# A change to a kernel

A Trainium2 kernel in raw Bass. Each change is traced through the code before it is run; then its result is given, and at the end why.

## The inputs

From the reference program:

~~~python
kernel_name = 'mk_seq_postln_d1_jaxref_r4_f06ab0'
_drawn_inputs = setup_inputs
def setup_inputs(seed: int=0):
    np.random.seed(seed)
    _w = jnp.asarray
    def _L0_attn_setup():
        import jax, jax.numpy as jnp
        import numpy as np
        D_MODEL = 256
        D_STATE = 128
        BATCH = 16
        SEQ = 512
        LN_EPS = 1e-05
        key = jax.random.key(seed)
        ks = jax.random.split(key, 4)
        x = jax.random.normal(ks[0], (BATCH, SEQ, D_MODEL), dtype=jnp.float32)
        A = jax.random.normal(ks[1], (D_STATE, D_STATE), dtype=jnp.float32) * 0.01
        B = jax.random.normal(ks[2], (D_STATE, D_MODEL), dtype=jnp.float32) * 0.01
        C = jax.random.normal(ks[3], (D_MODEL, D_STATE), dtype=jnp.float32) * 0.01
        D = jnp.ones((D_MODEL,), dtype=jnp.float32)
        gamma = jnp.ones((D_MODEL,), dtype=jnp.float32)
        beta = jnp.zeros((D_MODEL,), dtype=jnp.float32)
        return {'x': x, 'A': A, 'B': B, 'C': C, 'D': D, 'gamma': gamma, 'beta': beta}
    _L0_attn_in = _L0_attn_setup()
    def _L0_ffn_setup():
        import jax, jax.numpy as jnp
        import numpy as np
        B, S, H = (2, 1024, 256)
        I = 128
        E = 8
        TOPK = 2
        NGROUP = 2
        TOPK_GROUP = 1
        ROUTED_SCALE = 1.0
        def _silu(x):
            return x * jax.nn.sigmoid(x)
        key = jax.random.key(seed)
        ks = jax.random.split(key, 9)
        def w(k, shape, s=0.05):
            return jax.random.normal(k, shape, dtype=jnp.float32) * s
        return {'hidden_states': jax.random.normal(ks[0], (B, S, H), dtype=jnp.float32), 'router_weight': w(ks[1], (E, H)), 'correction_bias': w(ks[2], (E,)), 'w_gate': w(ks[3], (E, H, I)), 'w_up': w(ks[4], (E, H, I)), 'w_down': w(ks[5], (E, I, H)), 'sw_gate': w(ks[6], (H, I)), 'sw_up': w(ks[7], (H, I)), 'sw_down': w(ks[8], (I, H))}
    _L0_ffn_in = _L0_ffn_setup()
    _d = {'L0_attn_x': _L0_attn_in['x'], 'L0_attn_A': _L0_attn_in['A'], 'L0_attn_B': _L0_attn_in['B'], 'L0_attn_C': _L0_attn_in['C'], 'L0_attn_D': _L0_attn_in['D'], 'L0_attn_gamma': _L0_attn_in['gamma'], 'L0_attn_beta': _L0_attn_in['beta'], 'L0_ffn_router_weight': _L0_ffn_in['router_weight'], 'L0_ffn_correction_bias': _L0_ffn_in['correction_bias'], 'L0_ffn_w_gate': _L0_ffn_in['w_gate'], 'L0_ffn_w_up': _L0_ffn_in['w_up'], 'L0_ffn_w_down': _L0_ffn_in['w_down'], 'L0_ffn_sw_gate': _L0_ffn_in['sw_gate'], 'L0_ffn_sw_up': _L0_ffn_in['sw_up'], 'L0_ffn_sw_down': _L0_ffn_in['sw_down']}
    _x0 = _d['L0_attn_x']
    _d['L0_attn_x'] = jax.random.normal(jax.random.fold_in(jax.random.key(seed), 1), (2, 2048, 256), dtype=_x0.dtype)
    del _x0
    return _d
def setup_inputs(seed=0):
    import zlib
    import numpy as np
    out = dict(_drawn_inputs(seed))
    spreads = {'L0_attn_D': (1.0, 0.2), 'L0_attn_gamma': (1.0, 0.2), 'L0_attn_beta': (0.0, 0.1)}
    factors = {'L0_attn_A': 8.0, 'L0_attn_B': 6.224, 'L0_attn_C': 5.965}
    for name, (base, spread) in spreads.items():
        noise = np.random.default_rng([zlib.crc32(name.encode()), seed]).standard_normal(out[name].shape)
        drawn = base * np.exp(spread * noise) if base else spread * noise
        out[name] = jnp.asarray(drawn.astype(out[name].dtype))
    for name, factor in factors.items():
        out[name] = (out[name] * factor).astype(out[name].dtype)
    return out
~~~

## The kernel

This version passes the check below. Parts that the changes do not touch are left out, as marked.

~~~python
from contextlib import ExitStack
import concourse.bass as bass
from concourse import mybir
ALU = mybir.AluOpType
ACT = mybir.ActivationFunctionType
F32 = mybir.dt.float32
F16 = mybir.dt.float16
I32 = mybir.dt.int32
AX_X = mybir.AxisListType.X
RMAX = bass.bass_isa.ReduceOp.max
P = 128
LN_EPS = 1e-5
MET = 2.0 ** -20
def ssm_moe_kernel(nc, x, A, B, C, D, gamma, beta, router_weight, correction_bias,
                   w_gate, w_up, w_down, sw_gate, sw_up, sw_down, comb_dram, out):
    NB, S, DM = x.shape
    NS = A.shape[0]
    E, _, I = w_gate.shape
    KT = DM // P
    L = NB * S // P
    NCH = P // NB
    WARM = 4
    T4 = 4
    G = L // T4
    GT = T4 * P
    E1 = E + 1
    EPG = E // 2
    assert NS == P and I == P and DM == 2 * P and L % (2 * T4) == 0
    XS = 2.0 ** 11
    WTOP = 14
    with ExitStack() as ctx:
        def sb(name, shape, dt=F32):
            return ctx.enter_context(nc.sbuf_tensor(name, shape, dt))
        def sem(name):
            return ctx.enter_context(nc.semaphore(name))
        xres = sb("xres", [P, L, DM])
        xskip = sb("xskip", [P, L, DM])
        xT = sb("xT", [P, KT, L, P])
        states = sb("states", [P, L, P])
# ... lines 40 to 48 left out
        B_sb = sb("B_sb", [P, DM])
        C_sb = sb("C_sb", [P, KT, NS])
        rw_sb = sb("rw_sb", [E, DM])
        AT = sb("AT", [P, NS])
        BT = sb("BT", [P, KT, NS])
        CT = sb("CT", [P, KT, P])
        rwT = sb("rwT", [P, KT, E])
        rw16 = sb("rw16", [P, 2, KT, E], F16)
        D_bc = sb("D_bc", [P, DM])
        gamma_bc = sb("gamma_bc", [P, DM])
        beta_bc = sb("beta_bc", [P, DM])
        cbias_bc = sb("cbias_bc", [P, E])
        wg = sb("wg", [P, E1, KT, I])
        wu = sb("wu", [P, E1, KT, I])
        wd = sb("wd", [P, E1, DM])
        wg16 = sb("wg16", [P, 2, E1, KT, I], F16)
        wu16 = sb("wu16", [P, 2, E1, KT, I], F16)
        wd16 = sb("wd16", [P, 2, E1, DM], F16)
        wmax = sb("wmax", [P, 4])
        wmax_all = sb("wmax_all", [P, 4])
        wpow = sb("wpow", [P, 4])
        wscale = sb("wscale", [P, 4])
        g_un = sb("g_un", [P, 1])
        u_un = sb("u_un", [P, 1])
        l_un = sb("l_un", [P, 1])
        y_un = sb("y_un", [P, 2])
        late = xT[:, :, :, :].rearrange("p k l c -> p (k l c)")
        sg, gu, h = (late[:, i * 2 * GT:(i + 1) * 2 * GT].rearrange("p (b t) -> p b t", b=2) for i in range(3))
        gstates = late[:, 6 * GT:7 * GT].rearrange("p (t c) -> p t c", t=T4)
        comb_all = late[:, 7 * GT:(7 + E) * GT].rearrange("p (e t) -> p e t", e=E)
        x2 = wg[:, :, :, :].rearrange("p e k i -> p (e k i)")[:, 0:2 * T4 * DM].rearrange("p (a t d) -> p a t d", a=2, t=T4)
        y1 = wu[:, :, :, :].rearrange("p e k i -> p (e k i)")[:, 0:T4 * DM].rearrange("p (t d) -> p t d", t=T4)
        z2 = wd[:, :, :].rearrange("p e d -> p (e d)")[:, 0:T4 * DM].rearrange("p (t d) -> p t d", t=T4)
        st = sb("st", [P, 3, T4, 6])
        mv = sb("mv", [P, 3, T4, 2])
# ... lines 84 to 99 left out
        bank = [ctx.enter_context(nc.psum_tensor(f"bank{i}", [P, 512], F32)) for i in range(8)]
# ... lines 101 to 103 left out
        ps_comb, ps_misc = bank[6], bank[7]
# ... lines 105 to 109 left out
        AB_turned, AB_done, Cr_turned, Cr_done = sem("AB_turned"), sem("AB_done"), sem("Cr_turned"), sem("Cr_done")
        xT_turned, xT_first, xT_done = sem("xT_turned"), sem("xT_first"), sem("xT_done")
        seed_clear, scan_mm, scan_tanh = sem("seed_clear"), sem("scan_mm"), sem("scan_tanh")
        met_step, met_part, met_all, met_known = sem("met_step"), sem("met_part"), sem("met_all"), sem("met_known")
        fb_mm, fb_tanh, fb_kept = sem("fb_mm"), sem("fb_tanh"), sem("fb_kept")
        skip_done, res_done = sem("skip_done"), sem("res_done")
        wmax_part, wmax_known, wstep, weights_ready = sem("wmax_part"), sem("wmax_known"), sem("wstep"), sem("weights_ready")
        w_high = [sem(f"w_high{i}") for i in range(4)]
        def ahead_sems(prefix):
            names = ("c_done y1_done st1_done mv1_done scaled1 z1_done st2_done mv2_done x2_ready "
                     "rstd1_ready rstd2_ready x2_turned x2_high x2_low logits_done th_done choice_step route_step").split()
            return {name: sem(prefix + name) for name in names}
        main, again = ahead_sems(""), ahead_sems("again_")
        again_up, again_rstd_step = sem("again_up"), sem("again_rstd_step")
        gstates_ready, rstd_step, rstd3_ready = sem("gstates_ready"), sem("rstd_step"), sem("rstd3_ready")
        comb_turned, combT_ready, comb_written = sem("comb_turned"), sem("combT_ready"), sem("comb_written")
        comb_in = [sem(f"comb_in{e}") for e in range(E)]
        up_done, silu_done, gu_done, h_done, h_high, h_low, down_done = (
            sem("up_done"), sem("silu_done"), sem("gu_done"), sem("h_done"),
            sem("h_high"), sem("h_low"), sem("down_done"))
        last_down = sem("last_down")
# ... lines 131 to 136 left out
        WEIGHT_LOADS = [
# ... lines 138 to 142 left out
        NVEC = 3
        FIRST = 2
        HALVES = 2 * (len(pairs) - FIRST)
        PE_AT = {1: (0, 0), 2: (0, 1), 4: (1, 0), 5: (1, 1), 16: (4, 0), 17: (4, 1), 20: (5, 0), 21: (5, 1),
                 24: (6, 0), 25: (6, 1)}
        ACT_AT = {18: 5, 22: 6, 26: 7}
        UP_FROM = 26
        LOOP_G = 2
        NUP = 2 * 3 * KT
        CHOICE_STEPS, STEPS = 10, 6
        block = ctx.enter_context(nc.Block())
        @block.sync
        def _(sp):
            def load_x(n):
                parts = [(0, 2, x_in[chunks[n]]), (2, 4, x_rest)] if n == 0 else [(0, 4, x_in[chunks[n]])]
                for t0, t1, arrived in parts:
                    part = slice(chunks[n] * T4 + t0, chunks[n] * T4 + t1)
                    sp.dma_start(xres[:, part, :], x_dram[:, part, :]).then_inc(arrived, 16)
            def load_weights(i):
                routed, to_routed, shared, to_shared = WEIGHT_LOADS[i]
                sp.dma_start(to_routed, routed).then_inc(w_in[i], 16)
                sp.dma_start(to_shared, shared).then_inc(w_in[i], 16)
# ... lines 165 to 183 left out
            def send(tile, count):
                sp.wait_ge(out_ready, tile + count)
                sp.dma_start(out_dram[:, bass.ds(tile, count), :], xskip[:, bass.ds(tile, count), :]).then_inc(out_sent, 16)
            def spread_comb(g):
                sp.wait_ge(combT_ready, g + 1)
                there = comb_dram[:, bass.ds(g * GT, GT)]
                sp.dma_start(there, combT[:, :]).then_inc(comb_written, 16)
                sp.wait_ge(comb_written, (g + 1) * 16)
                for e in range(E):
                    if not isinstance(g, int):
                        sp.wait_ge(h_done, (g - 1) * E + (e + 1))
                    sp.dma_start(comb_all[:, e, :], comb_dram[e, bass.ds(g * GT, GT)].partition_broadcast(P)
                                 ).then_inc(comb_in[e], 16)
# ... lines 197 to 204 left out
        def _(pe):
# ... lines 206 to 211 left out
            def turn_Cr():
                pe.wait_ge(Cr_in, 16 * 2)
                for k in range(KT):
                    pe.transpose(ps_mats[1][:, k * P:(k + 1) * P], C_sb[:, k, :], ident[:, :])
                for k in range(KT):
                    last = pe.transpose(ps_mats[1][:, KT * P + k * E:KT * P + (k + 1) * E], rw_sb[:, k * P:(k + 1) * P],
                                        ident[0:E, 0:E])
                last.then_inc(Cr_turned, 1)
            def turn_x(n, k):
                pair = pairs[n]
                pe.wait_ge(x_rest if n == 1 else x_in[pair * 2 // T4], 16)
                for j in range(2):
                    last = pe.transpose(ps_xT[(2 * n + k) % 4][:, j * P:(j + 1) * P],
                                        xres[:, pair * 2 + j, k * P:(k + 1) * P], ident[:, :])
                last.then_inc(xT_turned, 1)
            def drive(s, tile):
                if s % 2 == 0 and s < 2 * FIRST:
                    pe.wait_ge(xT_first, s + 2)
                elif s % 2 == 0 and s < L:
                    pe.wait_ge(xT_done, s - 2 * FIRST + 2)
                for k in range(KT):
                    pe.matmul(ps_scan[s % 2][:, 0:P], BT[:, k, :], xT[:, k, tile, :], start=(k == 0), stop=False)
            def scan_step(s, tiles, before):
                if s:
                    pe.wait_ge(scan_tanh, s)
                pe.matmul(ps_scan[s % 2][:, 0:P], AT[:, :], before, start=False, stop=True).then_inc(scan_mm, 1)
                if s + 1 < len(tiles):
                    drive(s + 1, tiles[s + 1])
# ... lines 240 to 253 left out
            def piece(e, g, par, sems, halves=(0, 1)):
                for half in halves:
                    if e in (0, 1):
                        if half == 0 and e == 1:
                            pe.wait_ge(sems["y1_done"], g * 2 + 1)
                        elif half == 0 and (not isinstance(g, int) or g):
                            pe.wait_ge(sems["th_done"], g)
                        elif half == 0:
                            pe.wait_ge(Cr_done, 2)
                        if isinstance(g, int):
                            src = states[:, g * T4 + 2 * e + half, :]
                        else:
                            pe.wait_ge(gstates_ready, g - LOOP_G)
                            src = gstates[:, 2 * e + half, :]
                        pe.matmul(ps_misc[:, half * DM:(half + 1) * DM], src,
                                  CT[:, :, :].rearrange("p k d -> p (k d)"), start=True, stop=True).then_inc(sems["c_done"], 1)
                    elif e in (4, 5):
                        if half == 0 and e == 4:
                            pe.wait_ge(sems["x2_ready"], g * T4 + 2)
                        elif half == 0:
                            pe.wait_ge(sems["x2_low"], g * 2 + 1)
                        for j in range(2):
                            pe.transpose(ps_misc[:, (half * 2 + j) * P:(half * 2 + j + 1) * P],
                                         x2[:, par, 2 * (e - 4) + j, half * P:(half + 1) * P],
                                         ident[:, :]).then_inc(sems["x2_turned"], 1)
                    elif e == 6:
                        if half == 0:
                            pe.wait_ge(sems["x2_low"], g * 2 + 2)
                        for t in (2 * half, 2 * half + 1):
                            n = 0
                            for px, pw in ((0, 0), (0, 1), (1, 0)):
                                for k in range(KT):
                                    last = pe.matmul(ps_misc[:, t * E:(t + 1) * E], x2T[:, par, px, k, t * P:(t + 1) * P],
                                                     rw16[:, pw, k, :], start=(n == 0), stop=(n == 3 * KT - 1))
                                    n += 1
                            last.then_inc(sems["logits_done"], 1)
            def up_products(e, par, b, of=range(NUP)):
                for n in of:
                    ps, w = ((ps_g[b], wg16), (ps_u[b], wu16))[n // (NUP // 2)]
                    m = n % (NUP // 2)
                    pw, px = ((0, 0), (0, 1), (1, 0))[m % 3]
                    last = pe.matmul(ps[:, :], w[:, pw, e, m // 3, :], x2T[:, par, px, m // 3, :],
                                     start=(m == 0), stop=(m == NUP // 2 - 1))
                return last
            def up(g, e, par, b):
                n = g * E1 + e
                if not isinstance(n, int) or n >= 2:
                    pe.wait_ge(gu_done, n - 1)
                if e == 0:
                    pe.wait_ge(main["x2_low"], g * 2 + 2)
                up_products(e, par, b).then_inc(up_done, 1)
            def early_up(n):
                last = up_products(n // NUP, 0, n // NUP, of=(n % NUP,))
                if n % NUP == NUP - 1:
                    last.then_inc(up_done, 1)
# ... lines 309 to 342 left out
            def turn_comb(g):
                pe.wait_ge(main["route_step"], (g + 1) * STEPS)
                if not isinstance(g, int) or g:
                    pe.wait_ge(combT_ready, g)
                for t in range(T4):
                    last = pe.transpose(ps_comb[0:E, t * P:(t + 1) * P], comb[:, t, :], ident[:, :])
                last.then_inc(comb_turned, 1)
            def down_product(e, t, m, start=False):
                ph, pw = ((0, 0), (0, 1), (1, 0))[m]
                return pe.matmul(ps_y[t // 2][:, (t % 2) * DM:(t % 2 + 1) * DM],
                                 h16[:, e % 3, ph, t * P:(t + 1) * P], wd16[:, pw, e, :],
                                 start=start, stop=(e == E1 - 1 and m == 2), skip_group_check=True)
            def down(g, e):
                pe.wait_ge(h_low, g * E1 + (e + 1))
                if e == 0 and (not isinstance(g, int) or g):
                    pe.wait_ge(z2_done, 2 * g)
                for t in range(T4):
                    for m in range(3):
                        last = down_product(e, t, m, start=(e == 0 and t % 2 == 0 and m == 0))
                last.then_inc(down_done, 1)
            def group(g, par, first=False, final=False):
                for e in range(E1):
                    b = (par + e) % 2
                    if e < E1 - 1:
                        if e or not first:
                            up(g, e + 1, par, 1 - b)
                    elif not final:
                        up(g + 1, 0, 1 - par, 1 - b)
                        turn_comb(g + 1)
                    if e:
                        down(g, e - 1)
                    elif not first:
                        down(g - 1, E1 - 1)
                    if not final:
                        piece(e, g + 1, 1 - par, main)
            turn_comb(0)
            group(0, 0, first=True)
            group(1, 1)
            with pe.Fori(1, G // 2 - 1) as two:
                group(two * 2, 0)
                group(two * 2 + 1, 1)
            group(G - 2, 0)
            group(G - 1, 1, final=True)
# ... lines 386 to 393 left out
        def _(act):
            def piece(e, g, par, sems):
                if e in (5, 6):
                    half = e - 5
                    act.wait_ge(sems["x2_turned"], g * 8 + 4 * (half + 1))
                    nc.scalar.activation(
                        x2T[:, par, 0, :, half * 2 * P:(half + 1) * 2 * P],
                        ps_misc[:, :].rearrange("p (k t) -> p k t", k=KT), ACT.Copy, scale=XS).then_inc(sems["x2_high"], 1)
                elif e == 7:
                    act.wait_ge(sems["logits_done"], (g + 1) * T4)
                    if not isinstance(g, int) or g:
                        act.wait_ge(sems["choice_step"], g * CHOICE_STEPS)
                    nc.scalar.activation(th[:, :, :], ps_misc[:, 0:T4 * E].rearrange("p (t e) -> p t e", t=T4),
                                         ACT.Tanh, scale=l_un[:, 0:1]).then_inc(sems["th_done"], 1)
            act.wait_ge(seed_clear, 1)
            nc.scalar.activation(act_warm[:, :], seed[:, 0, 0:1], ACT.Silu)
            def step(s, dst):
                act.wait_ge(scan_mm, s + 1)
                nc.scalar.activation(dst, ps_scan[s % 2][:, 0:P], ACT.Tanh).then_inc(scan_tanh, 1)
# ... lines 413 to 443 left out
            def silu(g, e, b):
                n = g * E1 + e
                act.wait_ge(up_done, n + 1)
                if not isinstance(n, int) or n >= 2:
                    act.wait_ge(gu_done, n - 1)
                nc.scalar.activation(sg[:, b, :], ps_g[b][:, :], ACT.Silu, scale=g_un[:, 0:1]).then_inc(silu_done, 1)
            def high(g, e, b):
                n = g * E1 + e
                if e:
                    act.wait_ge(h_done, g * E + e)
                else:
                    act.wait_ge(gu_done, n + 1)
                if not isinstance(n, int) or n >= 3:
                    act.wait_ge(down_done, n - 2)
                nc.scalar.activation(h16[:, e % 3, 0, :], h[:, b, :], ACT.Copy).then_inc(h_high, 1)
            def copy_comb(g):
                act.wait_ge(comb_turned, g + 1)
                if not isinstance(g, int) or g:
                    act.wait_ge(comb_written, g * 16)
                nc.scalar.activation(combT[:, :], ps_comb[0:E, 0:GT], ACT.Copy).then_inc(combT_ready, 1)
            def group(g, par, first=False, final=False):
                for e in range(E1):
                    silu(g, e, (par + e) % 2)
                    if e == 0 and first:
                        copy_comb(0)
                    if e == 7 and not final:
                        piece(e, g + 1, 1 - par, main)
                    elif e == 8 and not final:
                        copy_comb(g + 1)
                    high(g, e, (par + e) % 2)
                    if e < 7 and not final:
                        piece(e, g + 1, 1 - par, main)
# ... lines 476 to 483 left out
        def _(dve):
# ... lines 485 to 487 left out
            nc.vector.tensor_copy(AT[:, :], ps_mats[0][:, 0:P])
            nc.vector.tensor_copy(BT[:, :, :].rearrange("p k n -> p (k n)"), ps_mats[0][:, P:(KT + 1) * P]).then_inc(AB_done, 1)
            UN = 2.0 ** -WTOP / XS
            HS = 2.0 ** 15 / (DM * DM * 4)
            WEIGHTS = [
                (0, wg[:, :, :, :].rearrange("p e k i -> p (e k i)"), wg16[:, :, :, :, :].rearrange("p a e k i -> p a (e k i)")),
                (1, wu[:, :, :, :].rearrange("p e k i -> p (e k i)"), wu16[:, :, :, :, :].rearrange("p a e k i -> p a (e k i)")),
                (2, rwT[:, :, :].rearrange("p k e -> p (k e)"), rw16[:, :, :, :].rearrange("p a k e -> p a (k e)")),
                (3, wd[:, :, :].rearrange("p e d -> p (e d)"), wd16[:, :, :, :].rearrange("p a e d -> p a (e d)"))]
            def greatest(i):
                nc.vector.tensor_reduce(wmax[:, i:i + 1], WEIGHTS[i][1], AX_X, ALU.max,
                                        apply_absolute_value=True).then_inc(wmax_part, 1)
            def scales():
                dve.wait_ge(wmax_known, 1)
                nc.vector.tensor_scalar(wpow[:, :], wmax_all[:, :], 2.0 ** -60, None, ALU.max).then_inc(wstep, 1)
                dve.wait_ge(wstep, 1)
                nc.vector.tensor_scalar(wpow[:, :].bitcast(I32), wpow[:, :].bitcast(I32), 0x7F800000, None,
                                        ALU.bitwise_and).then_inc(wstep, 1)
                dve.wait_ge(wstep, 2)
                nc.vector.tensor_scalar(wscale[:, :].bitcast(I32), wpow[:, :].bitcast(I32), -1.0,
                                        float((2 * 127 + WTOP) << 23), ALU.mult, ALU.add).then_inc(wstep, 1)
                nc.vector.tensor_scalar(g_un[:, :], wpow[:, 0:1], UN, None, ALU.mult).then_inc(wstep, 1)
                nc.vector.tensor_scalar(l_un[:, :], wpow[:, 2:3], 0.5 * UN, None, ALU.mult).then_inc(wstep, 1)
                nc.vector.tensor_scalar(y_un[:, 1:2], wpow[:, 3:4], wpow[:, 0:1], 2.0 ** -WTOP / HS, ALU.mult, ALU.mult).then_inc(wstep, 1)
                dve.wait_ge(wstep, 6)
                nc.vector.tensor_scalar(u_un[:, 0:1], wscale[:, 0:1], 2.0 ** -WTOP * UN * HS, None, ALU.mult).then_inc(wstep, 1)
                nc.vector.tensor_scalar(y_un[:, 0:1], y_un[:, 1:2], wpow[:, 1:2], None, ALU.mult).then_inc(wstep, 1)
                dve.wait_ge(wstep, 8)
            def split(i):
                _, flat, parts = WEIGHTS[i]
                nc.vector.tensor_scalar(parts[:, 0, :], flat, wscale[:, i:i + 1], None, ALU.mult).then_inc(w_high[i], 1)
                dve.wait_ge(w_high[i], 1)
                nc.vector.scalar_tensor_tensor(parts[:, 1, :], flat, wscale[:, i:i + 1], parts[:, 0, :],
                                               ALU.mult, ALU.subtract).then_inc(weights_ready, 1)
            for n in range(FIRST):
                for k in range(KT):
                    dve.wait_ge(xT_turned, 2 * n + k + 1)
                    nc.vector.tensor_copy(xT[:, k, pairs[n] * 2:pairs[n] * 2 + 2, :].rearrange("p j c -> p (j c)"),
                                          ps_xT[2 * n + k][:, 0:2 * P]).then_inc(xT_first, 1)
            dve.wait_ge(Cr_turned, 1)
            nc.vector.tensor_copy(rwT[:, :, :].rearrange("p k n -> p (k n)"),
                                  ps_mats[1][:, KT * P:KT * P + KT * E]).then_inc(Cr_done, 1)
            nc.vector.tensor_copy(CT[:, :, :].rearrange("p k n -> p (k n)"),
                                  ps_mats[1][:, 0:KT * P]).then_inc(Cr_done, 1)
            dve.wait_ge(Cr_done, 1)
            greatest(2)
            for i in (0, 1, 3):
                dve.wait_ge(w_in[min(i, 2)], 16 * 2)
                greatest(i)
            scales()
            for i in (0, 1, 3, 2):
                split(i)
            def stats(k, g, src, st_sem, mv_sem, t0, t1):
                for t in range(t0, t1):
                    nc.vector.bn_stats(st[:, k, t, :], src(t)).then_inc(st_sem, 1)
                dve.wait_ge(st_sem, g * T4 + t1)
                nc.vector.memset(carrier[:, :], 0.0)
                for t in range(t0, t1):
                    nc.vector.bn_aggr(mv[:, k, t, :], st[:, k, t, :]).then_inc(mv_sem, 1)
            def piece(e, g, par, sems):
                if e in (1, 2):
                    e -= 1
                    dve.wait_ge(sems["c_done"], g * T4 + 2 * (e + 1))
                    nc.vector.tensor_tensor(y1[:, 2 * e:2 * e + 2, :], ps_misc[:, :].rearrange("p (j d) -> p j d", j=2),
                                            xskip[:, bass.ds(g * T4 + 2 * e, 2), :], ALU.add).then_inc(sems["y1_done"], 1)
                    dve.wait_ge(sems["y1_done"], g * 2 + (e + 1))
                    stats(0, g, lambda t: y1[:, t, :], sems["st1_done"], sems["mv1_done"], 2 * e, 2 * e + 2)
                    dve.wait_ge(sems["mv1_done"], g * T4 + 2 * (e + 1))
                    for t in (2 * e, 2 * e + 1):
                        nc.vector.scalar_tensor_tensor(y1[:, t, :], y1[:, t, :], mv[:, 0, t, 0:1], gamma_bc[:, :],
                                                       ALU.subtract, ALU.mult).then_inc(sems["scaled1"], 1)
                elif e == 3:
                    dve.wait_ge(sems["rstd1_ready"], g + 1)
                    for t in range(T4):
                        dve.wait_ge(sems["scaled1"], g * T4 + (t + 1))
                        nc.vector.scalar_tensor_tensor(y1[:, t, :], y1[:, t, :], rstd[:, 0, 1, t:t + 1],
                                                       xres[:, g * T4 + t, :], ALU.mult, ALU.add).then_inc(sems["z1_done"], 1)
                    dve.wait_ge(sems["z1_done"], (g + 1) * T4)
                    stats(1, g, lambda t: y1[:, t, :], sems["st2_done"], sems["mv2_done"], 0, T4)
                elif e == 4:
                    dve.wait_ge(sems["rstd2_ready"], g + 1)
                    dve.wait_ge(sems["mv2_done"], (g + 1) * T4)
                    for t in range(T4):
                        nc.vector.tensor_scalar(x2[:, par, t, :], y1[:, t, :], mv[:, 1, t, 0:1],
                                                rstd[:, 1, 1, t:t + 1], ALU.subtract, ALU.mult).then_inc(sems["x2_ready"], 1)
                elif e in (5, 6):
                    half = e - 5
                    dve.wait_ge(sems["x2_high"], g * 2 + half + 1)
                    nc.vector.scalar_tensor_tensor(
                        x2T[:, par, 1, :, half * 2 * P:(half + 1) * 2 * P],
                        ps_misc[:, :].rearrange("p (k t) -> p k t", k=KT), XS,
                        x2T[:, par, 0, :, half * 2 * P:(half + 1) * 2 * P], ALU.mult, ALU.subtract).then_inc(sems["x2_low"], 1)
            tt, ts = nc.vector.tensor_tensor, nc.vector.tensor_scalar
            def choose(g, sems):
                done = 0
                def then(ins):
                    nonlocal done
                    done += 1
                    ins.then_inc(sems["choice_step"], 1)
                    dve.wait_ge(sems["choice_step"], g * CHOICE_STEPS + done)
                dve.wait_ge(sems["th_done"], g + 1)
                then(ts(score[:, :, :], th[:, :, :], 0.5, 0.5, ALU.mult, ALU.add))
                then(tt(choice[:, :, :], score[:, :, :], cbias_bc[:, :].unsqueeze(1).to_broadcast([P, T4, E]), ALU.add))
                by2 = choice[:, :, :].rearrange("p t (q a) -> p t q a", a=2)
                tt(more[:, :, :], by2[:, :, :, 0], by2[:, :, :, 1], ALU.max)
                then(tt(both[:, :, :], by2[:, :, :, 0], by2[:, :, :, 1], ALU.add))
                more2 = more[:, :, :].rearrange("p t (q a) -> p t q a", a=2)
                both2 = both[:, :, :].rearrange("p t (q a) -> p t q a", a=2)
                tt(top[:, :, :], both2[:, :, :, 0], both2[:, :, :, 1], ALU.max)
                then(tt(across[:, :, :], more2[:, :, :, 0], more2[:, :, :, 1], ALU.add))
                then(tt(top[:, :, :], top[:, :, :], across[:, :, :], ALU.max))
                tt(mask[:, :, 0:1], top[:, :, 0:1], top[:, :, 1:2], ALU.is_ge)
                then(tt(mask[:, :, 1:2], top[:, :, 0:1], top[:, :, 1:2], ALU.is_lt))
                by_group = choice[:, :, :].rearrange("p t (q a) -> p t q a", q=2)
                then(tt(by_group, by_group, mask[:, :, :].unsqueeze(3).to_broadcast([P, T4, 2, EPG]), ALU.mult))
                of_j = choice[:, :, :].unsqueeze(2).to_broadcast([P, T4, E, E])
                of_i = choice[:, :, :].unsqueeze(3).to_broadcast([P, T4, E, E])
                tt(ahead[:, :, :, :], of_j, of_i, ALU.is_gt)
                then(tt(level[:, :, :, :], of_j, of_i, ALU.is_equal))
                then(tt(level[:, :, :, :], level[:, :, :, :], lower[:, :, :].unsqueeze(1).to_broadcast([P, T4, E, E]), ALU.mult))
                then(tt(ahead[:, :, :, :], ahead[:, :, :, :], level[:, :, :, :], ALU.add))
                assert done == CHOICE_STEPS, done
            def weigh(g, sems):
                done = 0
                def then(ins):
                    nonlocal done
                    done += 1
                    ins.then_inc(sems["route_step"], 1)
                    dve.wait_ge(sems["route_step"], g * STEPS + done)
                then(nc.vector.tensor_reduce(rank[:, :, :], ahead[:, :, :, :], AX_X, ALU.add))
                flat = [v[:, :, :].rearrange("p t e -> p (t e)") for v in (kept, rank, score)]
                then(nc.vector.scalar_tensor_tensor(flat[0], flat[1], 2.0, flat[2], ALU.is_lt, ALU.mult))
                then(nc.vector.tensor_reduce(total[:, :, 0], kept[:, :, :], AX_X, ALU.add))
                then(ts(total[:, :, 1], total[:, :, 0], 1e-20, None, ALU.add))
                then(nc.vector.reciprocal(total[:, :, 0], total[:, :, 1]))
                if not isinstance(g, int) or g:
                    dve.wait_ge(comb_turned, g)
                then(tt(comb[:, :, :], kept[:, :, :], total[:, :, 0:1].to_broadcast([P, T4, E]), ALU.mult))
                assert done == STEPS, done
            dve.wait_ge(res_done, 2)
            dve.wait_ge(weights_ready, 4)
            for e in range(E1):
                piece(e, 0, 0, main)
            choose(0, main)
            weigh(0, main)
            dve.wait_ge(scan_tanh, WARM + 2 * L)
            nc.vector.tensor_tensor(met_diff[:, :, :],
                                    states[:, L - 1, :].rearrange("p (b c) -> p b c", b=NB)[:, :, 0:NCH - 1],
                                    seed[:, :, 1:NCH], ALU.subtract).then_inc(met_step, 1)
            dve.wait_ge(met_step, 1)
            nc.vector.tensor_reduce(met_row[:, 0:1], met_diff[:, :, :].rearrange("p b c -> p (b c)"), AX_X, ALU.max,
                                    apply_absolute_value=True).then_inc(met_part, 1)
            dve.wait_ge(met_all, 1)
            nc.vector.tensor_scalar(met[:, :], met_row[:, 1:2], MET, None, ALU.is_le).then_inc(met_known, 1)
            dve.wait_ge(met_known, 1)
            runs_met = dve.value_load(met[0:1, 0:1], min_val=0, max_val=1)
# ... lines 644 to 648 left out
            def inner(g, e, b):
                n = g * E1 + e
                dve.wait_ge(silu_done, n + 1)
                if not isinstance(n, int) or n >= 2:
                    dve.wait_ge(h_low, n - 1)
                if e == 0:
                    nc.vector.scalar_tensor_tensor(h[:, b, :], ps_u[b][:, :], u_un[:, 0:1], sg[:, b, :],
                                                   ALU.mult, ALU.mult).then_inc(gu_done, 1)
                else:
                    nc.vector.scalar_tensor_tensor(gu[:, b, :], ps_u[b][:, :], u_un[:, 0:1], sg[:, b, :],
                                                   ALU.mult, ALU.mult).then_inc(gu_done, 1)
                    dve.wait_ge(gu_done, n + 1)
                    dve.wait_ge(comb_in[e - 1], (g + 1) * 16)
                    nc.vector.tensor_tensor(h[:, b, :], comb_all[:, e - 1, :], gu[:, b, :], ALU.mult).then_inc(h_done, 1)
            def close(step, g, par):
                if step == 0:
                    dve.wait_ge(down_done, (g + 1) * E1)
                    for j in range(2):
                        part = x2[:, par, 2 * j:2 * j + 2, :]
                        nc.vector.scalar_tensor_tensor(z2[:, 2 * j:2 * j + 2, :], ps_y[j][:, :].rearrange("p (j d) -> p j d", j=2), y_un[:, 0:1],
                                                       part, ALU.mult, ALU.add).then_inc(z2_done, 1)
                elif step == 1:
                    dve.wait_ge(z2_done, (g + 1) * 2)
                    stats(2, g, lambda t: z2[:, t, :], st3_done, mv3_done, 0, T4)
                else:
                    dve.wait_ge(rstd3_ready, g + 1)
                    dve.wait_ge(mv3_done, (g + 1) * T4)
                    for t in range(T4):
                        nc.vector.tensor_scalar(xskip[:, g * T4 + t, :], z2[:, t, :], mv[:, 2, t, 0:1],
                                                rstd[:, 2, 1, t:t + 1], ALU.subtract, ALU.mult).then_inc(out_ready, 1)
            def group(g, par, first=False, final=False):
                for e in range(E1):
                    if e == 1 and first:
                        piece(1, 1, 1, main)
                    inner(g, e, (par + e) % 2)
                    if e in (1, 5, 6) and not first:
                        close((1, 5, 6).index(e), g - 1, 1 - par)
                    if not final:
                        if e > 1 or not first:
                            piece(e, g + 1, 1 - par, main)
                        if e == 7:
                            choose(g + 1, main)
                            weigh(g + 1, main)
# ... lines 692 to 713 left out
        def _(pool):
# ... lines 715 to 726 left out
            nc.gpsimd.tensor_scalar(D_bc[:, :], D_bc[:, :], 1.0, None, ALU.add).then_inc(const_step, 1)
            pool.wait_ge(const_step, 4)
            def skip(n):
                c = chunks[n]
                pool.wait_ge(x_in[c], 16)
                if n == 0:
                    pool.wait_ge(x_rest, 16)
                nc.gpsimd.tensor_tensor(xskip[:, c * T4:(c + 1) * T4, :], xres[:, c * T4:(c + 1) * T4, :],
                                        D_bc[:, :].unsqueeze(1).to_broadcast([P, T4, DM]), ALU.mult).then_inc(skip_done, 1)
            def residual(n):
                c = chunks[n]
                pool.wait_ge(skip_done, n + 1)
                pool.wait_ge(xT_turned, T4 * (n + 1))
                nc.gpsimd.tensor_tensor(xres[:, c * T4:(c + 1) * T4, :], xres[:, c * T4:(c + 1) * T4, :],
                                        beta_bc[:, :].unsqueeze(1).to_broadcast([P, T4, DM]), ALU.add).then_inc(res_done, 1)
            for n in range(L // T4):
                skip(n)
                if n == 6:
                    pool.wait_ge(wmax_part, 4)
                    nc.gpsimd.partition_all_reduce(wmax_all[:, :], wmax[:, :], P, RMAX).then_inc(wmax_known, 1)
            pool.wait_ge(vecs_in, 16 * NVEC)
            for n in range(L // T4 - 2):
                residual(n)
            def copy_states(g):
                pool.wait_ge(main["c_done"], g * T4)
                nc.gpsimd.tensor_copy(gstates[:, :, :], states[:, bass.ds(g * T4, T4), :]).then_inc(gstates_ready, 1)
            def rsqrt(k, g, mv_sem, step_sem, ready, count, t0=0, t1=T4):
                pool.wait_ge(mv_sem, g * T4 + t1)
                nc.gpsimd.tensor_tensor(rstd[:, k, 0, t0:t1], mv[:, k, t0:t1, 1], eps[:, t0:t1], ALU.add).then_inc(step_sem, 1)
                pool.wait_ge(step_sem, count + 1)
                nc.gpsimd.tensor_tensor(rstd[:, k, 1, t0:t1], rstd[:, k, 0, t0:t1], neghalf[:, t0:t1], ALU.pow).then_inc(ready, 1)
            rsqrt(0, 0, main["mv1_done"], rstd_step, main["rstd1_ready"], 0)
            residual(L // T4 - 2)
            rsqrt(1, 0, main["mv2_done"], rstd_step, main["rstd2_ready"], 1)
            residual(L // T4 - 1)
            pool.wait_ge(met_part, 1)
            nc.gpsimd.partition_all_reduce(met_row[:, 1:2], met_row[:, 0:1], P, RMAX).then_inc(met_all, 1)
            pool.wait_ge(met_known, 1)
            runs_met = pool.value_load(met[0:1, 0:1], min_val=0, max_val=1)
            with pool.If(runs_met == 0):
                rsqrt(0, 0, again["mv1_done"], again_rstd_step, again["rstd1_ready"], 0)
                rsqrt(1, 0, again["mv2_done"], again_rstd_step, again["rstd2_ready"], 1)
            def low(g, e, b):
                pool.wait_ge(h_high, g * E1 + (e + 1))
                nc.gpsimd.tensor_tensor(h16[:, e % 3, 1, :], h[:, b, :], h16[:, e % 3, 0, :], ALU.subtract).then_inc(h_low, 1)
            def group(g, par, first=False, final=False):
                count = g * 3 + (2 if first else 1)
                if not isinstance(g, int):
                    copy_states(g + 1)
                for e in range(E1):
                    low(g, e, (par + e) % 2)
                    if e == 2 and not final:
                        rsqrt(0, g + 1, main["mv1_done"], rstd_step, main["rstd1_ready"], count)
                    elif e == 3 and not final:
                        rsqrt(1, g + 1, main["mv2_done"], rstd_step, main["rstd2_ready"], count + 1)
                    elif e == 5 and not first:
                        rsqrt(2, g - 1, mv3_done, rstd_step, rstd3_ready, count + (0 if final else 2))
# ... lines 784 to 792 left out
_INS = ["L0_attn_x", "L0_attn_A", "L0_attn_B", "L0_attn_C", "L0_attn_D", "L0_attn_gamma", "L0_attn_beta",
        "L0_ffn_router_weight", "L0_ffn_correction_bias", "L0_ffn_w_gate", "L0_ffn_w_up", "L0_ffn_w_down",
        "L0_ffn_sw_gate", "L0_ffn_sw_up", "L0_ffn_sw_down"]
def kernel(**inputs):
# ... lines 797 to 801 left out
    for name in _INS:
        a = np.ascontiguousarray(inputs[name])
        arrays[f"in_{name}_dram"] = a
        args.append(nc.dram_tensor(f"in_{name}_dram", a.shape, mybir.dt.from_np(a.dtype), kind="ExternalInput").ap())
    shape = inputs["L0_attn_x"].shape
    args.append(nc.dram_tensor("comb_dram", (*inputs["L0_ffn_router_weight"].shape[:1], shape[0] * shape[1]), F32,
                               kind="Internal").ap())
    args.append(nc.dram_tensor("out_0_dram", shape, F32, kind="ExternalOutput").ap())
# ... lines 810 to 813 left out
~~~

## The check

Each version is built for the chip and then run in the instruction-level simulator with its race detector on. The run must end, and the outputs must be finite and agree with the reference within bounds. A version can fail by a data race, a semaphore race, a deadlock, NaN or inf, wrong values, a read of memory that it has not written, or a refusal by the build. The simulator fills memory that was never written with NaN and refuses most reads of bytes that still belong to an earlier tile.

## Change 1, to the kernel above

~~~diff
--- before.py
+++ after.py
@@ -52,6 +52,7 @@
         AT = sb("AT", [P, NS])
         BT = sb("BT", [P, KT, NS])
         CT = sb("CT", [P, KT, P])
+        C16 = sb("C16", [P, 2, KT, P], F16)
         rwT = sb("rwT", [P, KT, E])
         rw16 = sb("rw16", [P, 2, KT, E], F16)
         D_bc = sb("D_bc", [P, DM])
@@ -64,17 +65,18 @@
         wg16 = sb("wg16", [P, 2, E1, KT, I], F16)
         wu16 = sb("wu16", [P, 2, E1, KT, I], F16)
         wd16 = sb("wd16", [P, 2, E1, DM], F16)
-        wmax = sb("wmax", [P, 4])
-        wmax_all = sb("wmax_all", [P, 4])
-        wpow = sb("wpow", [P, 4])
-        wscale = sb("wscale", [P, 4])
+        wmax = sb("wmax", [P, 5])
+        wmax_all = sb("wmax_all", [P, 5])
+        wpow = sb("wpow", [P, 5])
+        wscale = sb("wscale", [P, 5])
         g_un = sb("g_un", [P, 1])
         u_un = sb("u_un", [P, 1])
+        c_un = sb("c_un", [P, 1])
         l_un = sb("l_un", [P, 1])
         y_un = sb("y_un", [P, 2])
         late = xT[:, :, :, :].rearrange("p k l c -> p (k l c)")
         sg, gu, h = (late[:, i * 2 * GT:(i + 1) * 2 * GT].rearrange("p (b t) -> p b t", b=2) for i in range(3))
-        gstates = late[:, 6 * GT:7 * GT].rearrange("p (t c) -> p t c", t=T4)
+        states16 = late[:, 6 * GT:7 * GT].bitcast(F16).rearrange("p (a t c) -> p a t c", a=2, t=T4)
         comb_all = late[:, 7 * GT:(7 + E) * GT].rearrange("p (e t) -> p e t", e=E)
         x2 = wg[:, :, :, :].rearrange("p e k i -> p (e k i)")[:, 0:2 * T4 * DM].rearrange("p (a t d) -> p a t d", a=2, t=T4)
         y1 = wu[:, :, :, :].rearrange("p e k i -> p (e k i)")[:, 0:T4 * DM].rearrange("p (t d) -> p t d", t=T4)
@@ -114,14 +116,14 @@
         fb_mm, fb_tanh, fb_kept = sem("fb_mm"), sem("fb_tanh"), sem("fb_kept")
         skip_done, res_done = sem("skip_done"), sem("res_done")
         wmax_part, wmax_known, wstep, weights_ready = sem("wmax_part"), sem("wmax_known"), sem("wstep"), sem("weights_ready")
-        w_high = [sem(f"w_high{i}") for i in range(4)]
+        w_high = [sem(f"w_high{i}") for i in range(5)]
         def ahead_sems(prefix):
             names = ("c_done y1_done st1_done mv1_done scaled1 z1_done st2_done mv2_done x2_ready "
                      "rstd1_ready rstd2_ready x2_turned x2_high x2_low logits_done th_done choice_step route_step").split()
             return {name: sem(prefix + name) for name in names}
         main, again = ahead_sems(""), ahead_sems("again_")
         again_up, again_rstd_step = sem("again_up"), sem("again_rstd_step")
-        gstates_ready, rstd_step, rstd3_ready = sem("gstates_ready"), sem("rstd_step"), sem("rstd3_ready")
+        states_high, states_low, rstd_step, rstd3_ready = sem("states_high"), sem("states_low"), sem("rstd_step"), sem("rstd3_ready")
         comb_turned, combT_ready, comb_written = sem("comb_turned"), sem("combT_ready"), sem("comb_written")
         comb_in = [sem(f"comb_in{e}") for e in range(E)]
         up_done, silu_done, gu_done, h_done, h_high, h_low, down_done = (
@@ -147,7 +149,6 @@
                  24: (6, 0), 25: (6, 1)}
         ACT_AT = {18: 5, 22: 6, 26: 7}
         UP_FROM = 26
-        LOOP_G = 2
         NUP = 2 * 3 * KT
         CHOICE_STEPS, STEPS = 10, 6
         block = ctx.enter_context(nc.Block())
@@ -260,13 +261,17 @@
                             pe.wait_ge(sems["th_done"], g)
                         elif half == 0:
                             pe.wait_ge(Cr_done, 2)
-                        if isinstance(g, int):
-                            src = states[:, g * T4 + 2 * e + half, :]
+                        dst = ps_misc[:, half * DM:(half + 1) * DM]
+                        t = 2 * e + half
+                        if isinstance(g, int) and g == 0:
+                            last = pe.matmul(dst, states[:, t, :], CT[:, :, :].rearrange("p k d -> p (k d)"),
+                                             start=True, stop=True)
                         else:
-                            pe.wait_ge(gstates_ready, g - LOOP_G)
-                            src = gstates[:, 2 * e + half, :]
-                        pe.matmul(ps_misc[:, half * DM:(half + 1) * DM], src,
-                                  CT[:, :, :].rearrange("p k d -> p (k d)"), start=True, stop=True).then_inc(sems["c_done"], 1)
+                            pe.wait_ge(states_low, g)
+                            for m, (ps, pc) in enumerate(((0, 0), (0, 1), (1, 0))):
+                                last = pe.matmul(dst, states16[:, ps, t, :], C16[:, pc, :, :].rearrange("p k d -> p (k d)"),
+                                                 start=(m == 0), stop=(m == 2))
+                        last.then_inc(sems["c_done"], 1)
                     elif e in (4, 5):
                         if half == 0 and e == 4:
                             pe.wait_ge(sems["x2_ready"], g * T4 + 2)
@@ -376,6 +381,7 @@
                     if not final:
                         piece(e, g + 1, 1 - par, main)
             turn_comb(0)
+            pe.wait_ge(weights_ready, 5)
             group(0, 0, first=True)
             group(1, 1)
             with pe.Fori(1, G // 2 - 1) as two:
@@ -466,6 +472,10 @@
                     silu(g, e, (par + e) % 2)
                     if e == 0 and first:
                         copy_comb(0)
+                    if e == 0 and not final:
+                        act.wait_ge(main["c_done"], (g + 1) * T4)
+                        nc.scalar.activation(states16[:, 0, :, :], states[:, bass.ds((g + 1) * T4, T4), :],
+                                             ACT.Copy, scale=XS).then_inc(states_high, 1)
                     if e == 7 and not final:
                         piece(e, g + 1, 1 - par, main)
                     elif e == 8 and not final:
@@ -493,7 +503,8 @@
                 (0, wg[:, :, :, :].rearrange("p e k i -> p (e k i)"), wg16[:, :, :, :, :].rearrange("p a e k i -> p a (e k i)")),
                 (1, wu[:, :, :, :].rearrange("p e k i -> p (e k i)"), wu16[:, :, :, :, :].rearrange("p a e k i -> p a (e k i)")),
                 (2, rwT[:, :, :].rearrange("p k e -> p (k e)"), rw16[:, :, :, :].rearrange("p a k e -> p a (k e)")),
-                (3, wd[:, :, :].rearrange("p e d -> p (e d)"), wd16[:, :, :, :].rearrange("p a e d -> p a (e d)"))]
+                (3, wd[:, :, :].rearrange("p e d -> p (e d)"), wd16[:, :, :, :].rearrange("p a e d -> p a (e d)")),
+                (4, CT[:, :, :].rearrange("p k d -> p (k d)"), C16[:, :, :, :].rearrange("p a k d -> p a (k d)"))]
             def greatest(i):
                 nc.vector.tensor_reduce(wmax[:, i:i + 1], WEIGHTS[i][1], AX_X, ALU.max,
                                         apply_absolute_value=True).then_inc(wmax_part, 1)
@@ -507,12 +518,13 @@
                 nc.vector.tensor_scalar(wscale[:, :].bitcast(I32), wpow[:, :].bitcast(I32), -1.0,
                                         float((2 * 127 + WTOP) << 23), ALU.mult, ALU.add).then_inc(wstep, 1)
                 nc.vector.tensor_scalar(g_un[:, :], wpow[:, 0:1], UN, None, ALU.mult).then_inc(wstep, 1)
+                nc.vector.tensor_scalar(c_un[:, :], wpow[:, 4:5], UN, None, ALU.mult).then_inc(wstep, 1)
                 nc.vector.tensor_scalar(l_un[:, :], wpow[:, 2:3], 0.5 * UN, None, ALU.mult).then_inc(wstep, 1)
                 nc.vector.tensor_scalar(y_un[:, 1:2], wpow[:, 3:4], wpow[:, 0:1], 2.0 ** -WTOP / HS, ALU.mult, ALU.mult).then_inc(wstep, 1)
-                dve.wait_ge(wstep, 6)
+                dve.wait_ge(wstep, 7)
                 nc.vector.tensor_scalar(u_un[:, 0:1], wscale[:, 0:1], 2.0 ** -WTOP * UN * HS, None, ALU.mult).then_inc(wstep, 1)
                 nc.vector.tensor_scalar(y_un[:, 0:1], y_un[:, 1:2], wpow[:, 1:2], None, ALU.mult).then_inc(wstep, 1)
-                dve.wait_ge(wstep, 8)
+                dve.wait_ge(wstep, 9)
             def split(i):
                 _, flat, parts = WEIGHTS[i]
                 nc.vector.tensor_scalar(parts[:, 0, :], flat, wscale[:, i:i + 1], None, ALU.mult).then_inc(w_high[i], 1)
@@ -531,6 +543,7 @@
                                   ps_mats[1][:, 0:KT * P]).then_inc(Cr_done, 1)
             dve.wait_ge(Cr_done, 1)
             greatest(2)
+            greatest(4)
             for i in (0, 1, 3):
                 dve.wait_ge(w_in[min(i, 2)], 16 * 2)
                 greatest(i)
@@ -548,8 +561,13 @@
                 if e in (1, 2):
                     e -= 1
                     dve.wait_ge(sems["c_done"], g * T4 + 2 * (e + 1))
-                    nc.vector.tensor_tensor(y1[:, 2 * e:2 * e + 2, :], ps_misc[:, :].rearrange("p (j d) -> p j d", j=2),
-                                            xskip[:, bass.ds(g * T4 + 2 * e, 2), :], ALU.add).then_inc(sems["y1_done"], 1)
+                    dst, sums = y1[:, 2 * e:2 * e + 2, :], ps_misc[:, :].rearrange("p (j d) -> p j d", j=2)
+                    skip = xskip[:, bass.ds(g * T4 + 2 * e, 2), :]
+                    if isinstance(g, int) and g == 0:
+                        nc.vector.tensor_tensor(dst, sums, skip, ALU.add).then_inc(sems["y1_done"], 1)
+                    else:
+                        nc.vector.scalar_tensor_tensor(dst, sums, c_un[:, 0:1], skip, ALU.mult, ALU.add
+                                                       ).then_inc(sems["y1_done"], 1)
                     dve.wait_ge(sems["y1_done"], g * 2 + (e + 1))
                     stats(0, g, lambda t: y1[:, t, :], sems["st1_done"], sems["mv1_done"], 2 * e, 2 * e + 2)
                     dve.wait_ge(sems["mv1_done"], g * T4 + 2 * (e + 1))
@@ -628,6 +646,8 @@
             dve.wait_ge(weights_ready, 4)
             for e in range(E1):
                 piece(e, 0, 0, main)
+                if e == 4:
+                    split(4)
             choose(0, main)
             weigh(0, main)
             dve.wait_ge(scan_tanh, WARM + 2 * L)
@@ -681,6 +701,10 @@
                     if e == 1 and first:
                         piece(1, 1, 1, main)
                     inner(g, e, (par + e) % 2)
+                    if e == 0 and not final:
+                        dve.wait_ge(states_high, g + 1)
+                        nc.vector.scalar_tensor_tensor(states16[:, 1, :, :], states[:, bass.ds((g + 1) * T4, T4), :], XS,
+                                                       states16[:, 0, :, :], ALU.mult, ALU.subtract).then_inc(states_low, 1)
                     if e in (1, 5, 6) and not first:
                         close((1, 5, 6).index(e), g - 1, 1 - par)
                     if not final:
@@ -742,14 +766,11 @@
             for n in range(L // T4):
                 skip(n)
                 if n == 6:
-                    pool.wait_ge(wmax_part, 4)
+                    pool.wait_ge(wmax_part, 5)
                     nc.gpsimd.partition_all_reduce(wmax_all[:, :], wmax[:, :], P, RMAX).then_inc(wmax_known, 1)
             pool.wait_ge(vecs_in, 16 * NVEC)
             for n in range(L // T4 - 2):
                 residual(n)
-            def copy_states(g):
-                pool.wait_ge(main["c_done"], g * T4)
-                nc.gpsimd.tensor_copy(gstates[:, :, :], states[:, bass.ds(g * T4, T4), :]).then_inc(gstates_ready, 1)
             def rsqrt(k, g, mv_sem, step_sem, ready, count, t0=0, t1=T4):
                 pool.wait_ge(mv_sem, g * T4 + t1)
                 nc.gpsimd.tensor_tensor(rstd[:, k, 0, t0:t1], mv[:, k, t0:t1, 1], eps[:, t0:t1], ALU.add).then_inc(step_sem, 1)
@@ -771,8 +792,6 @@
                 nc.gpsimd.tensor_tensor(h16[:, e % 3, 1, :], h[:, b, :], h16[:, e % 3, 0, :], ALU.subtract).then_inc(h_low, 1)
             def group(g, par, first=False, final=False):
                 count = g * 3 + (2 if first else 1)
-                if not isinstance(g, int):
-                    copy_states(g + 1)
                 for e in range(E1):
                     low(g, e, (par + e) % 2)
                     if e == 2 and not final:
~~~

### Trace

1. Hunks in order.
- Buffers: `C16` [P,2,2,128] F16. `wmax`, `wmax_all`, `wpow`, `wscale` go to 5 columns. `c_un` is new. `gstates` becomes `states16` on the same slice 6*GT:7*GT of `late` (xT).
- Semaphores: `w_high` gets a fifth member; `gstates_ready` goes; `states_high` and `states_low` come. `LOOP_G` goes.
- PE `piece` e 0/1: for g=0 the float product; otherwise three F16 products into `ps_misc` after `states_low`.
- PE: `pe.wait_ge(weights_ready, 5)` before `group(0)`.
- ACT group: at e=0, `states16[:, 0]` is written and `states_high` incremented.
- DVE: WEIGHTS entry 4, `c_un`, the `wstep` waits 7 and 9, `greatest(4)`, the scaled y1 form, `split(4)` after piece 4, and `states16[:, 1]` with `states_low`.
- Pool: `wmax_part` wait is 5; `copy_states` and its call are removed.

2. Shapes. L = 2*2048/128 = 32, G = 8, GT = 512. The slice 3072:3584 of `late` holds 512 fp32, or 1024 F16, which equals 2*4*128. `C16` flat per part is KT*P = 256, matching `CT` flattened. `C16` adds 1024 bytes a partition, small growth. The ACT Copy reads SBUF and writes SBUF F16; the DVE op has two SBUF tensor inputs on all 128 partitions, both starting in quadrant 0. The F16 matmul operands lie in SBUF with a 256-column output, half of a 2 KiB bank. These are legal.

3. Arithmetic. States are tanh results, so `scale=XS` gives at most 2048. `wscale` is 2^14 over the power below the maximum, so scaled C stays below 2^15, inside F16. The product carries 2^11 * 2^14 / wpow. `c_un = wpow[:, 4:5] * UN` with UN = 2^-14/2^11 undoes exactly that. The dropped low*low term is tiny. Values agree.

4. `wstep` counts: wpow max 1, bitwise and 2, `wscale` 3, `g_un` 4, `c_un` 5, `l_un` 6, `y_un` column 1 at 7. The wait is 7. Then `u_un` 8 and `y_un` column 0 at 9; the wait is 9. `c_un` is covered by both. This matches.

5. `wmax_part`: `greatest` runs for 2, 4, 0, 1, 3, so five increments and Pool waits for 5. All five columns of `wmax` are written before `partition_all_reduce`. Those increments come from one engine and the wait needs all of them.

6. Who writes what `greatest(4)` reads? It reads `CT[:, :, :]`. The writer is DVE: `nc.vector.tensor_copy(CT..., ps_mats[1][:, 0:KT * P]).then_inc(Cr_done, 1)`. That is the second increment of `Cr_done`; the first belongs to the `rwT` copy. The wait ahead is `dve.wait_ge(Cr_done, 1)`, met by the `rwT` copy alone. Then `greatest(2)` reads `rwT`, which that wait covers, and `greatest(4)` reads `CT`.

7. Does something else order the CT copy before `greatest(4)`? Between them stand the `Cr_done >= 1` wait and the issue of `greatest(2)`. Neither `greatest` waits for anything. `Cr_done >= 2` is waited for only by PE in the printed lines (`pe.wait_ge(Cr_done, 2)`). Both are DVE instructions, but the Trainium skill's VectorE page says the drain does not make a same-engine read-after-write safe and that a semaphore is the ordering. It also reports that one intervening DVE op removed the stale read in its measurement. So on silicon the value would probably be right, while the dependence has no semaphore. Program order is all that remains.

8. Does the rest of the DVE code depend on such a gap? `split` waits on `w_high[i]` between its two ops; `choose` and `weigh` wait after each dependent step; `stats` waits `st_sem` before `bn_aggr` though a `memset` also stands between. The very wait at `Cr_done` 1 guards a same-engine read of `rwT`, with the CT copy standing between writer and reader. In the old code that intervening op did not replace the wait. The new read of CT has no counterpart, and a detector that orders by semaphores sees write and read of `CT` unordered.

9. `split(4)` reads CT after `wmax_known`, which follows `wmax_part` 5; completion of those later DVE instructions, in a strict FIFO engine, comes after the CT copy. It reads `wscale` after `wstep` 9. It increments `weights_ready` to 5 while the earlier `dve.wait_ge(weights_ready, 4)` is already past. PE waits 5 before `group(0)`, and DVE reaches `split(4)` after piece 4 of g=0, whose PE side is issued before `turn_comb(0)`, which needs its result. No cycle shows; the left-out PE lines between cannot be read.

10. `states16` over iterations. g=0: ACT waits `c_done` 4 and writes the high part of tiles 4..7, `states_high` 1. DVE waits 1, writes the low part, `states_low` 1. PE piece(0, 1) waits 1. At loop group 2, ACT waits `c_done` 12, so the four matmul groups for state group 2 have finished with both parts before the overwrite, and DVE writes after `states_high` 3. At g=6 the wait is 28; g=7 is final and converts nothing. The old PE wait in the loop is replaced by `states_low, g`.

11. Is xT still read when ACT first overwrites slice 3072:3584, now for state group 1 rather than 3? The ACT `step` waits `scan_mm` of each scan step, and each matmul that increments it follows its own `drive` on PE, whose matmuls complete in order. ACT has taken those steps before `group(0)`, where `silu` already overwrites `sg` in the same xT. The fallback lines are left out. Ordered as far as printed.

12. Cycle through the new waits? In group g, e=0: ACT runs `silu`, then the conversion; DVE runs `inner(g, 0)` on `silu_done`, then waits `states_high`; ACT `high` waits `gu_done`, already given by `inner`. PE runs `up(g, 1)` and `down(g-1, 8)`, which need nothing from the new steps of g, then piece 0. It advances.

13. Weighing: counts, aliasing, scaling and the new handshakes close. What stays open is the unordered write and read of `CT` at `greatest(4)`, present on every schedule and early in the run. The simulator's value may well be right, so the forecast is a report by the race detector on `CT`.

Verdict before the run: it fails with a data race (chance of passing: 17 in 100).

### Result

The version failed with a data race.

~~~text
RaceCondition: Single-core race (core 0)
READ(CT) without proper synchronization with prior op WRITE(CT) which is DVE instruction #10, but this READ is only synchronized with DVE instructions through #9.
Prior Instruction I-3377 : DVE TensorCopy out=[dt.float32@CT_set:[[256, 128], [1, 256]]] in=[dt.float32@bank7_set:[[512, 128], [1, 256]]]  update:S[Cr_done]++1
Current Instruction I-3380 : DVE TensorReduce out=[dt.float32@wmax_set+4:[[5, 128], [1, 1]]] in=[dt.float32@CT_set:[[256, 128], [1, 256]]] op=AluOpType.max axis=AxisListType.X apply_absolute_value=True  update:S[wmax_part]++1
~~~

## Trying a fix

Steps 6 and 7 found it: I-3377, DVE instruction #10, is the CT copy and the second Cr_done increment, while I-3380 is greatest(4), synchronized only through #9, the rwT copy. A wait for Cr_done 2 immediately before greatest(4) supplies the missing order.

~~~diff
--- before.py
+++ after.py
@@ -544,4 +544,5 @@
             dve.wait_ge(Cr_done, 1)
             greatest(2)
+            dve.wait_ge(Cr_done, 2)
             greatest(4)
             for i in (0, 1, 3):
~~~

Both counted increments come from DVE copies issued before the wait, so Cr_done reaches 2 without help from another engine and greatest(4) then follows the CT write. No count or space changes. The states16, weights_ready and wstep handshakes recount cleanly; the remaining risk is a second race hidden behind the first, most likely in the left-out scan or fallback lines. Chance of passing: 85 in 100.

The patched version passed the check.

The pass confirms that the missing count was the only fault the check had to report on the branches this run took; the patched version was not run on a chip. The patch cures the race: the `CT` copy must complete before `greatest(4)` starts. `greatest(2)` still needs only count 1. Raising the existing `dve.wait_ge(Cr_done, 1)` to 2 would also do, but would hold `greatest(2)` as well.

## Why change 1 failed

The rule comes from the message and from the VectorE page's warning about DRAIN: program order on DVE does not order a read after a write.

Before the change, DVE read only `rwT` there, and PE, the reader of `CT`, waited for `Cr_done` 2.

On a chip, the intervening `greatest(2)` probably made the value correct, so this is mainly the checker's objection; the page's measurement covered other access shapes.

The trace in hindsight. The forecast of a race on `CT` was right. Steps 6 and 7 decided it and hold. Step 8 rightly expected the detector not to count the intervening op as an ordering.

Recounting agrees with `wstep` 7 and 9, `wmax_part` 5, the 1024 F16 elements of `states16`, and `c_done` 12 and 28.

Steps 9 and 11 leaned partly on left-out PE and fallback lines. The patched version, which differs from the failing one only in the wait, settles for the simulator, on the branches that its run took, the doubts about a cycle at `weights_ready` 5, the reuse of the `xT` slice, the scaling and the new handshakes. The second race that the forecast of the try allowed for did not show.

To carry over. When a change adds a read of a buffer, even on the engine that wrote it, see that a wait or an explicit drain before the read covers that write, since a neighbouring copy on the same semaphore may meet a lower count.
